# A change to a kernel

A Trainium2 kernel in raw Bass. Each change is traced through the code before it is run; then its result is given, and at the end why.

## The inputs

From the reference program:

~~~python
kernel_name = 'mk_decoder_postln_d1_seqx_r4_be1f2b'
~~~

The reference program's inputs, by name, type and shape:

~~~text
x: float32 [16, 128, 256]
ctx_1024: float32 [16, 128, 256]
L0_attn_Wq: float32 [256, 256]
L0_attn_bq: float32 [256]
L0_attn_Wk: float32 [256, 256]
L0_attn_bk: float32 [256]
L0_attn_Wv: float32 [256, 256]
L0_attn_bv: float32 [256]
L0_attn_Wo: float32 [256, 256]
L0_attn_bo: float32 [256]
L0_attn_ln_g: float32 [256]
L0_attn_ln_b: float32 [256]
L0_xattn_Wq: float32 [256, 256]
L0_xattn_bq: float32 [256]
L0_xattn_Wk: float32 [256, 256]
L0_xattn_bk: float32 [256]
L0_xattn_Wv: float32 [256, 256]
L0_xattn_bv: float32 [256]
L0_xattn_Wo: float32 [256, 256]
L0_xattn_bo: float32 [256]
L0_ffn_wg1: float32 [256, 64]
L0_ffn_bg1: float32 [64]
L0_ffn_wg2: float32 [64, 8]
L0_ffn_w_in: float32 [8, 256, 512]
L0_ffn_w_out: float32 [8, 512, 256]
~~~

## The kernel

This version passes the check below. Parts that the changes do not touch are left out, as marked.

~~~python
from contextlib import ExitStack
import numpy as np
import concourse.bass as bass
from concourse import mybir
f32 = mybir.dt.float32
f16 = mybir.dt.float16
bf16 = mybir.dt.bfloat16
ACT = mybir.ActivationFunctionType
ALU = mybir.AluOpType
AX = mybir.AxisListType
NB, S, D = 16, 128, 256
NH, DH = 16, 16
NE, HID, G = 8, 512, 64
P = 128
KC = D // P
HC = HID // P
WSCALE = 256.0
# ... lines 18 to 23 left out
HALVES = 2
TW = HALVES * P
UNITS = (2 * NB * S + NE * (P - 1)) // P
SMALL = NE + (UNITS - NE) % 2
BIG = (UNITS - SMALL) // HALVES
MAXT = BIG + SMALL
WHOLE = [-(-(2 * S * seen - NE * (TW - 1)) // TW) for seen in EDGE[1:]]
FULL, MID = WHOLE[0], WHOLE[-1]
NX = 7
NW = 5
CAP = NB * S + TW
RW = D + 8
# ... lines 36 to 42 left out
def decoder_layer(nc, x, ctx, wpack, rows, vecs, wg1, bg1, wg2, w_in, w_out, out):
# ... lines 44 to 46 left out
    with es:
# ... lines 48 to 75 left out
        QV = pair("QV", [P, 2 * D])
# ... lines 77 to 86 left out
        QKT = pair("QKT", [P, 2 * KC, P])
        ST = pair("ST", [P, KC, P])
        OT = pair("OT", [P, KC, P])
# ... lines 90 to 93 left out
        R = pair("R", [P, 2, D])
        R1, R2 = ([r[:, k, :] for r in R] for k in range(2))
        X1 = pair("X1", [P, D])
        X1T = pair("X1T", [P, KC, P])
        K2 = pair("K2", [P, KC, P])
        V2 = pair("V2", [P, NH, 32])
# ... lines 100 to 107 left out
        NT = pair("NT", [P, 2, KC, P])
        O2T = [t[:, 0, :, :] for t in NT]
        REC = sb("REC", [P, NB, RW])
        X2T = pair("X2T", [P, KC, P])
# ... lines 112 to 114 left out
        TX = [rows_all[:].rearrange("p b d -> p (b d)")[:, HALVES * RW * k:HALVES * RW * (k + 1)]
# ... lines 116 to 129 left out
        second = sb("second", [P, NB])
# ... lines 131 to 141 left out
        before = sb("before", [P, P], f16)
# ... lines 143 to 162 left out
        dest = sb("dest", [P, 2, NB], mybir.dt.int32)
# ... lines 164 to 167 left out
        gate = free[:, 216:216 + 4 * MAXT].rearrange("p (t v f) -> p t v f", v=2, f=HALVES)
# ... lines 169 to 187 left out
        HF = [scratch[:, 1024 * k:1024 * k + 1024].rearrange("p (h t) -> p h t", h=HC) for k in range(2)]
        HH = [t[:].bitcast(f16).rearrange("p (h t) -> p h t", h=HC) for t in QV]
        HL = [t[:].rearrange("p k d -> p (k d)").bitcast(f16).rearrange("p (h t) -> p h t", h=HC) for t in R]
        Y = [t[:].rearrange("p c t -> p (c t)").rearrange("p (f d) -> p f d", f=HALVES) for t in QKT]
# ... lines 192 to 196 left out
        bank = [es.enter_context(nc.psum_tensor(f"bank{i}", [P, 512], f32)) for i in range(8)]
        def chunks(t, n, w=P):
            return t[:, 0:n * w].rearrange("p (c w) -> p c w", c=n)
# ... lines 200 to 236 left out
        s_tld = [sem(f"s_tld{k}") for k in range(NX)]
        s_tT, s_tTh, s_tTl = sem("s_tT"), sem("s_tTh"), sem("s_tTl")
        s_wt = [sem(f"s_wt{k}") for k in range(NW)]
        s_y, s_tables = sem("s_y"), sem("s_tables")
        s_yld = [sem(f"s_yld{g}") for g in range(NB // GT)]
        s_blank = sem("s_blank")
        s_ewh, s_ewl, s_up, s_hf = sem("s_ewh"), sem("s_ewl"), sem("s_up"), sem("s_hf")
        s_hh, s_hl, s_dn = sem("s_hh"), sem("s_hl"), sem("s_dn")
        s_put = [[sem(f"s_put{k}{f}") for f in range(HALVES)] for k in range(2)]
# ... lines 246 to 255 left out
        def halves(t):
            return HALVES if t < BIG else 1
        def upto(t):
            return HALVES * min(t, BIG) + max(t - BIG, 0)
# ... lines 260 to 263 left out
        def split3(pe, dst, a_h, a_l, b_h, b_l, n=KC):
# ... lines 265 to 283 left out
        def _(sp):
# ... lines 285 to 307 left out
            sp.dma_start(rows_of(slice(NE * CAP, NE * CAP + TW)), blanks).then_inc(s_spare, 16)
# ... lines 309 to 325 left out
            def tile_load(t, first=None):
                if t >= NX:
                    sp.wait_ge(s_y, upto(t - NX + 1))
                if t == BIG:
                    sp.wait_ge(s_tables, NG + 2)
                n = halves(t)
                first = first_of(t) if first is None else first
                sp.dma_start(TX[t % NX][:, 0:n, :], rows_of(bass.ds(first, n * P), n)).then_inc(s_tld[t % NX], 16)
# ... lines 334 to 337 left out
            sp.wait_ge(s_tables, 1)
# ... lines 339 to 343 left out
            sp.wait_ge(s_tables, 2)
# ... lines 345 to 352 left out
            sp.wait_ge(s_tables, 3)
# ... lines 354 to 357 left out
            sp.wait_ge(s_tables, NG + 1)
            def tile_weights(t):
# ... lines 360 to 363 left out
                if k >= NW:
                    sp.wait_ge(s_dn, t - NW + 1)
# ... lines 366 to 378 left out
            for f in range(HALVES):
                for r in range(2):
                    sp.wait_ge(s_put[r][f], 16 * put_of(r, f))
# ... lines 382 to 391 left out
        def _(pool):
# ... lines 393 to 399 left out
            for p in range(2):
                pool.memset(NM[p][:], 0.0).then_inc(s_cst, 1)
                pool.memset(V2[p][:], 0.0).then_inc(s_cst, 1)
# ... lines 403 to 429 left out
            pool.iota(spare_i[:], [[TW, MAXT], [P, HALVES]], base=0, channel_multiplier=1).then_inc(s_cst, 1)
# ... lines 431 to 438 left out
            def norm(n, p, b, src, dst, signal):
# ... lines 440 to 442 left out
                pool.tensor_scalar(dst, src, mv[n][p][:, 0:1], rstd[n][p][:], ALU.subtract, ALU.mult).then_inc(signal, 1)
            def scatter(n):
# ... lines 445 to 448 left out
                pool.indirect_dma_start(bkt, bass.IndirectOffsetOnAxis(ap=dest[:, k, b:b + 1], axis=0), REC[:, b, :], None)\
                    .then_inc(s_scat[group(b)], 16)
            def emit(step, b, p, half):
                if step == "qs":
# ... lines 453 to 455 left out
                    pool.tensor_tensor(QS[p][:].rearrange("p (h d) -> p h d", h=NH),
                                       QV[p][:, 0:D].rearrange("p (h d) -> p h d", h=NH),
                                       qmax[p][:].unsqueeze(2).to_broadcast([P, NH, DH]),
                                       ALU.subtract).then_inc(s_qs, 1)
                if step == "qn":
                    pool.wait_ge(s_qrec, b + 1)
                    pool.tensor_tensor(QE[p][:].rearrange("p (h d) -> p h d", h=NH),
                                       QE[p][:].rearrange("p (h d) -> p h d", h=NH),
                                       qrec[p][:].unsqueeze(2).to_broadcast([P, NH, DH]),
                                       ALU.mult).then_inc(s_qn, 1)
# ... lines 466 to 472 left out
                if step == "pw0":
# ... lines 474 to 476 left out
                if step == "n1":
# ... lines 478 to 480 left out
                    norm(1, p, b, R1[p], X1[p][:], s_x1)
                if step == "x1b":
# ... lines 483 to 490 left out
                if step == "nr":
                    pool.wait_ge(s_cstb, 6)
                    pool.wait_ge(s_nt, b + 1)
                    pool.tensor_scalar(NT[p][:, 1, :, :], NT[p][:, 1, :, :], -1.0, 2.0, ALU.mult, ALU.add).then_inc(s_two, 1)
                    pool.wait_ge(s_two, b + 1)
                    pool.tensor_tensor(O2T[p], O2T[p], NT[p][:, 1, :, :], ALU.mult).then_inc(s_o2T, 1)
                if step in ("pw1", "pw2"):
                    power(int(step[-1]), p, b)
                if step == "n2":
                    norm(2, p, b, R2[p], REC[:, b, 0:D], s_x2)
                if step == "sc":
# ... lines 502 to 506 left out
                if step == "past_nat":
                    pool.wait_ge(s_nat, 4 * b + 4)
                if step == "past_pv":
                    pool.wait_ge(s_pv, 4 * b + 4)
                if step == "past_mT":
                    pool.wait_ge(s_mT, b + 1)
# ... lines 513 to 520 stand in the diff
                pool.wait_ge(s_home, t + 1)
                for f in range(halves(t)):
                    pool.wait_ge(s_y, upto(t) + f + 1)
                    pool.nop(nofuse=True)
                    pool.indirect_dma_start(parts, bass.IndirectOffsetOnAxis(ap=home[:, t, f:f + 1], axis=0),
                                            Y[t % 2][:, f, :], None).then_inc(s_put[t % 2][f], 16)
            for t in range(MAXT):
                put(t)
            def sum_of_choices(g):
                rows = slice(GT * g, GT * g + GT)
                pool.wait_ge(s_yld[g], 32)
                pool.tensor_tensor(rows_all[:, rows, :], PT[0][:, rows, :], PT[1][:, rows, :], ALU.add).then_inc(s_fadd, 1)
            for g in range(NB // GT):
                rows = slice(GT * g, GT * g + GT)
# ... lines 535 to 539 left out
        def _(act):
            act.preload_act_table_set("natural_log_exp_and_others")
            def weights_high(q):
                cols = (slice(0, 512), slice(512, 768), slice(768, 1280))[q]
                act.wait_ge(s_w_ld[q], 16)
                act.activation(wh[:, :, cols], stage[:, :, cols], ACT.Copy, scale=PSCALE).then_inc(s_wsp_h, 1)
            weights_high(0)
            def gate_hidden(lo, hi):
# ... lines 548 to 551 left out
                act.activation(pairs, pairs, ACT.Gelu,
                               bias=bg1_c[:], scale=2.0).then_inc(s_gg, 1)
            def copy(dst, src, signal, scale=1.0):
                act.activation(dst, src, ACT.Copy, scale=scale).then_inc(signal, 1)
            def tile_high(t):
                act.wait_ge(s_tT, t + 1)
                if t >= 2:
# ... lines 559 to 564 stand in the diff
                    if past(b, 2):
                        act.wait_ge(s_qv_ps, b - 1)
                        act.wait_ge(s_k_ps, b - 1)
                        act.wait_ge(s_kv_ps, b - 1)
                    copy(XCTh[p][:], chunks(bank[B_XC], 2 * KC), s_xcTh)
                if step == "wh":
                    weights_high(b)
                if step == "gw":
                    act.wait_ge(s_vec_ld, 16)
                    act.wait_ge(s_fold_ps, BO_PS)
                    for c in range(KC):
                        act.activation(wf[:, c, FO:FO + D], wf[:, c, FO:FO + D], ACT.Copy,
                                       scale=vec[:, VG + c:VG + c + 1]).then_inc(s_wo_fold, 1)
                if step == "ke":
# ... lines 579 to 582 left out
                    for c in range(KC):
                        act.activation(KE[p][:, c, :], bank[B_KK][:, c * P:(c + 1) * P], ACT.Exp,
                                       bias=knb[p][:, c:c + 1], scale=1.0 / PSCALE,
# ... lines 586 to 591 left out
                if step == "qkT":
# ... lines 593 to 595 left out
                    copy(QKT[p][:], chunks(bank[B_QK], 2 * KC), s_qkT)
                if step == "OT":
# ... lines 598 to 600 left out
                    copy(OT[p][:], chunks(bank[B_O], KC), s_oT)
                if step == "X1T":
# ... lines 603 to 605 left out
                    copy(X1T[p][:], chunks(bank[B_X1], KC), s_x1sb)
                if step == "K2":
# ... lines 608 to 610 left out
                    for c in range(KC):
                        act.activation(K2[p][:, c, :], bank[B_KV][:, c * P:(c + 1) * P], ACT.Identity,
                                       bias=vec[:, VK2 + c:VK2 + c + 1], scale=1.0 / PSCALE).then_inc(s_k2, 1)
                if step == "V2":
# ... lines 615 to 617 left out
                    copy(V2[p][:].rearrange("p (i q) w -> p i (q w)", q=2).rearrange("p i (x d) -> p i x d", d=DH)[:, :, 0:4:3, :],
                         bank[B_KV][:, D:2 * D].rearrange("p (i q d) -> p i q d", q=2, d=DH), s_v2, 1.0 / PSCALE)
                if step == "QM0":
# ... lines 621 to 623 left out
                    for q in range(2):
                        act.activation(QM[p][:, 0, q, :], bank[B_Q2][:, 0:P], ACT.Identity,
                                       bias=bq2m[:, q, 0:1], scale=mask2[:, q:q + 1]).then_inc(s_qm0, 1)
                if step == "MTc":
# ... lines 628 to 631 left out
                if step[:-1] == "ex":
# ... lines 633 to 636 left out
                    act.activation(EX[p][:, u, :, :], chunks(bank[SC_BANK[u]], 4), ACT.Exp, scale=DH ** -0.5)\
                       .then_inc(s_ex, 1)
                if step == "lns":
                    act.wait_ge(s_pv, 4 * b + 4)
                    act.activation(LS[p][:], bank[B_PV][:, D:2 * D].rearrange("p (c t) -> p c t", c=KC), ACT.Ln).then_inc(s_ln, 1)
                if step == "rec":
# ... lines 643 to 645 left out
                    act.activation(RS[p][:], LS[p][:], ACT.Exp, scale=-1.0).then_inc(s_rec, 1)
                if step == "gelu":
                    gate_hidden(EDGE[b], EDGE[b + 1])
                if step == "forth":
                    act.preload_act_table(ACT.Gelu)
                if step == "back":
                    act.preload_act_table_set("natural_log_exp_and_others")
                if step == "exps":
                    act.wait_ge(s_off, b + 1)
                    rows = slice(EDGE[b], EDGE[b + 1])
                    act.activation(LE[:, rows, :], L[:, rows, :], ACT.Exp).then_inc(s_le, 1)
                if step == "second":
                    act.wait_ge(s_gap, b + 1)
                    rows = slice(EDGE[b], EDGE[b + 1])
                    act.activation(second[:, rows], gap[:, rows], ACT.Exp).then_inc(s_second, 1)
                if step == "lcp":
                    act.wait_ge(s_l_ps, 1)
                    copy(LG[:].rearrange("p b e -> p (b e)"), LGP[0], s_lcp)
                if step == "pcp":
                    act.wait_ge(s_cnt_ps, 1)
# ... lines 666 to 671 stand in the diff
                        act.wait_ge(s_gh, b // 2)
                    copy(X2T[p][:], chunks(bank[B_X2], KC), s_x2sb)
                if step == "gcp" and b % 2:
                    act.wait_ge(s_gh, half + 1)
                    if b >= EARLY:
                        act.wait_ge(s_l_ps, 1)
                    copy(GG[:, half % (EARLY // 2), :], bank[B_GH][:, 0:P], s_gcp)
                if step == "ewh" and b >= 1:
                    e, q = (b - 1) // 2, (b - 1) % 2
                    act.wait_ge(s_ewld[q], 16 * (e + 1))
                    act.activation(EW_v[:, e, 0, q, :], EWF[q], ACT.Copy, scale=WSCALE).then_inc(s_ewh, 1)
            pipeline("XCTh:0 wh:1 XCTh:1 wh:2 qe:0 ke:0 gw:0 qkT:0 qe:1 ke:1 OT:0 K2:0 V2:0 XCTh:2 qkT:1 X1T:0 qe:2 ke:2 OT:1 QM0:0 ewh:1",
                     "ex0/4 ex1/4 ex2/4 ex3/4 XCTh/0 qkT/1 X2T/6 K2/2 X1T/2 MTc/3 V2/2 lns/4 rec/4 ewh/1 "
# ... lines 685 to 713 stand in the diff
            for f in range(HALVES):
                for r in range(2):
                    act.wait_ge(s_put[r][f], 16 * put_of(r, f))
            for g in range(NB // GT):
                act.dma_start(PT[1][:, GT * g:GT * g + GT, :],
                              parts[SPARE + NB * S:SPARE + 2 * NB * S].rearrange("(s b) d -> s b d", b=NB)[:, GT * g:GT * g + GT, :])\
                   .then_inc(s_yld[g], 16)
            for b in range(NB):
                if b % GT == 0:
                    act.wait_ge(s_fnm, b // GT + 1)
                act.activation(rows_all[:, b, :], rows_all[:, b, :], ACT.Identity, scale=frs[:, b:b + 1],
                               bias=fnm[:, b:b + 1]).then_inc(s_fy, 1)
        @block.vector
        def _(dve):
# ... lines 728 to 732 left out
            def weights_low(q):
                dve.wait_ge(s_wsp_h, q + 1)
                cols = (slice(0, 512), slice(512, 768), slice(768, 1280))[q]
                for c in range(KC):
                    dve.scalar_tensor_tensor(wl[:, c, cols], stage[:, c, cols], PSCALE, wh[:, c, cols],
                                             ALU.mult, ALU.subtract).then_inc(s_wsp_l, 1)
# ... lines 739 to 744 left out
            def wo_middle():
                dve.wait_ge(s_fold_ps, MEAN_PS)
                for c in range(KC):
                    dve.tensor_tensor(wf[:, c, FO:FO + D], wf[:, c, FO:FO + D], bank[B_AO][:, D:2 * D], ALU.subtract)\
                       .then_inc(s_folded, 1)
            def masks():
                dve.wait_ge(s_cstb, 6)
                small(dve.tensor_reduce(mask2[:], blockmask[:, 0:P:DH].rearrange("p (a q) -> p q a", q=2), AX.X, ALU.add))
                for q in range(2):
                    small(dve.tensor_scalar(bq2m[:, q, :], vec[:, VQ2:VQ2 + KC], mask2[:, q:q + 1], None, ALU.mult))
            def constants():
                dve.wait_ge(s_cstb, 12)
                small(dve.tensor_copy(along[:], along_i[:]))
                small(dve.tensor_scalar(steps[:], along[:], float(TW), None, ALU.mult))
                small(dve.tensor_scalar(ecap[:], along[:, 0:NE], float(CAP), None, ALU.mult))
                small(dve.tensor_scalar(down8[:], along[:, 0:NE], -1.0, float(NE), ALU.mult, ALU.add))
# ... lines 761 to 763 left out
            def stats(n, p, b, src):
# ... lines 765 to 772 left out
                dve.tensor_scalar(veps[n][p][:], mv[n][p][:, 1:2], grow, grow * EPS, ALU.mult, ALU.add).then_inc(s_ve[n], 1)
            groups = [slice(EDGE[g], EDGE[g + 1]) for g in range(NG)]
            def wide(t):
                return t.unsqueeze(2).to_broadcast([P, t.shape[1], NE])
            def choice(g, k):
# ... lines 778 to 789 left out
                small(dve.tensor_tensor(score[:, rows, :], score[:, rows, :],
                                        down8[:].unsqueeze(1).to_broadcast([P, n, NE]), ALU.mult))
                small(dve.tensor_reduce(mark, score[:, rows, :], AX.X, ALU.max))
                small(dve.tensor_tensor(sel[:, k, rows, :], score[:, rows, :], wide(mark), ALU.is_equal))
                if k == 0:
                    small(dve.scalar_tensor_tensor(rest[:, rows, :], sel[:, 0, rows, :], -1e30, logits, ALU.mult, ALU.add))
                    dve.tensor_tensor(L[:, rows, :], logits, wide(highest[:, 0, rows]), ALU.subtract).then_inc(s_off, 1)
                else:
                    dve.tensor_tensor(selh[:, rows, :], sel[:, 0, rows, :], sel[:, 1, rows, :], ALU.add).then_inc(s_sel, 1)
                    dve.tensor_tensor(gap[:, rows], highest[:, 1, rows], highest[:, 0, rows], ALU.subtract).then_inc(s_gap, 1)
            def first_gate(g):
# ... lines 801 to 804 left out
                small(dve.tensor_scalar(REC[:, rows, RG], lrec[:, rows], 1.0 / WSCALE, None, ALU.mult))
            def second_gate(g):
                rows = groups[g]
                dve.wait_ge(s_second, g + 1)
                dve.tensor_tensor(REC[:, rows, RG + 1], second[:, rows], REC[:, rows, RG], ALU.mult).then_inc(s_rec_ok, 1)
            def destinations(g):
# ... lines 811 to 819 left out
                small(dve.tensor_tensor(spick[:, :, rows, :], sel[:, :, rows, :],
                                        at_row[:, rows, :].unsqueeze(1).to_broadcast([P, 2, n, NE]), ALU.mult))
# ... lines 822 to 824 left out
                dve.tensor_copy(dest[:, :, rows], dest_f[:, :, rows]).then_inc(s_dest, 1)
# ... lines 826 to 831 left out
            def starts(first):
                small(dve.tensor_tensor(ahead[:], lower[:], ntile[:].unsqueeze(1).to_broadcast([P, NE, NE]), ALU.mult))
# ... lines 834 to 836 left out
            def tables_experts(lo, hi, n, hit):
# ... lines 838 to 841 left out
                small(dve.tensor_scalar(down_f[:, lo:hi], texp_f[:, lo:hi], -1.0, float(NE), ALU.mult, ALU.add))
                small(dve.tensor_scalar(texp[:, lo:hi], texp_f[:, lo:hi], float(NE - 1), None, ALU.min))
            def tables(lo, hi, part=None):
                n = hi - lo
                hit = passed[:, lo:hi, :] if lo else passed0[:]
                rows = halves(lo) * P
                if part != 1:
                    tables_experts(lo, hi, n, hit)
                if part == 0:
                    return
                small(dve.scalar_tensor_tensor(origin[:, 0:NE], start[:], -float(rows), ecap[:], ALU.mult, ALU.add))
                if lo:
                    small(dve.scalar_tensor_tensor(origin[:, 0:NE], used[:], float(TW), origin[:, 0:NE], ALU.mult, ALU.add))
                small(dve.tensor_tensor(hit, along[:, 0:NE + 1].unsqueeze(1).to_broadcast([P, n, NE + 1]),
                                        texp_f[:, lo:hi].unsqueeze(2).to_broadcast([P, n, NE + 1]), ALU.is_equal))
                small(dve.tensor_tensor(hit, hit,
                                        origin[:].unsqueeze(1).to_broadcast([P, n, NE + 1]), ALU.mult))
                small(dve.tensor_reduce(base_f[:, lo:hi], hit, AX.X, ALU.add))
                small(dve.scalar_tensor_tensor(base_f[:, lo:hi], along[:, lo:hi], float(rows), base_f[:, lo:hi],
                                               ALU.mult, ALU.add))
                dve.tensor_scalar(base[:, lo:hi], base_f[:, lo:hi], float(NE * CAP), None, ALU.min).then_inc(s_tables, 1)
            def take(limit):
                small(dve.tensor_scalar(room[:], start[:], -1.0, float(limit), ALU.mult, ALU.add))
                small(dve.tensor_scalar(room[:], room[:], 0.0, None, ALU.max))
                small(dve.tensor_tensor(room[:], room[:], ntile[:], ALU.min))
            def whole_tiles(g, part):
                first = WHOLE[g - 1] if g else 0
                if part == 0:
                    over_steps(total[:] if g else PLC[:, EARLY, :], 1, ALU.is_ge)
                    if g:
                        small(dve.tensor_tensor(ntile[:], ntile[:], used[:], ALU.subtract))
                    starts(first)
                if part in (1, 2):
                    tables(first, WHOLE[g], part - 1)
                if part == 3:
                    take(WHOLE[g])
                    if g:
                        small(dve.tensor_tensor(used[:], used[:], room[:], ALU.add))
                    else:
                        small(dve.tensor_copy(used[:], room[:]))
            def big_tiles(part):
                if part == 0:
                    whole_tiles(NG - 1, 3)
                    over_steps(total[:], 0, ALU.is_gt)
                if part == 1:
                    small(dve.tensor_copy(odd[:], ntile[:]))
                    small(dve.tensor_scalar(total[:], total[:], float(P), None, ALU.subtract))
                    over_steps(total[:], 0, ALU.is_gt)
                    small(dve.tensor_tensor(odd[:], odd[:], ntile[:], ALU.add))
                    small(dve.tensor_tensor(ntile[:], ntile[:], used[:], ALU.subtract))
                if part == 2:
                    starts(MID)
                    small(dve.tensor_scalar(start[:], start[:], float(BIG), None, ALU.min))
                    small(dve.tensor_scalar(room[:], start[:], -1.0, float(BIG), ALU.mult, ALU.add))
                    small(dve.tensor_tensor(ntile[:], ntile[:], room[:], ALU.min))
                    small(dve.tensor_tensor(big[:], used[:], ntile[:], ALU.add))
                if part == 3:
                    tables(MID, BIG, 0)
                if part == 4:
                    tables(MID, BIG, 1)
            def small_tiles(part):
                if part == 0:
                    small(dve.tensor_copy(used[:], big[:]))
                    small(dve.scalar_tensor_tensor(ntile[:], big[:], -2.0, odd[:], ALU.mult, ALU.add))
                    starts(BIG)
                if part == 1:
                    tables(BIG, MAXT, 0)
                if part == 2:
                    tables(BIG, MAXT, 1)
            def tables_of_round(t):
                if t < 5:
                    big_tiles(t)
                elif t < 8:
                    small_tiles(t - 5)
            def tile_low(t):
                dve.wait_ge(s_tTh, t + 1)
                if t >= 2:
                    dve.wait_ge(s_up, t - 1)
                n = halves(t) * P
                dve.tensor_tensor(TXl[t % 2][:, :, 0:n], chunks(bank[7 - t % 2], KC, n), TXh[t % 2][:, :, 0:n], ALU.subtract)\
                   .then_inc(s_tTl, 1)
            def whose(t):
                n = halves(t)
                rows = TX[t % NX][:, 0:n, :]
                small(dve.tensor_scalar(mine[:, 0:n, :], rows[:, :, RB:RB + 2], down_f[:, t:t + 1], None, ALU.is_equal))
                small(dve.tensor_tensor(picked[:, :, 0:n, :], rows[:, :, RG:RG + 4].rearrange("p f (v k) -> p v f k", v=2),
# ... lines 928 to 933 stand in the diff
                    dve.wait_ge(s_xcTh, b + 1)
                    dve.tensor_tensor(XCTl[p][:], chunks(bank[B_XC], 2 * KC), XCTh[p][:], ALU.subtract).then_inc(s_xcTl, 1)
                if step == "wl":
                    weights_low(b)
                if step == "bofold":
                    bo_fold()
# ... lines 940 to 945 left out
                if step == "qvsb":
# ... lines 947 to 952 left out
                    dve.scalar_tensor_tensor(QV[p][:], bank[B_QV][:, :], 1.0 / PSCALE, rowb[:, RQV:RQV + 2 * D],
                                             ALU.mult, ALU.add).then_inc(s_qv_sb, 1)
                if step == "kmax":
# ... lines 956 to 958 left out
                    dve.tensor_reduce(kmax[p][:], chunks(bank[B_KK], KC), AX.X, ALU.max).then_inc(s_km, 1)
                    dve.wait_ge(s_km, 2 * b + 1)
                    dve.scalar_tensor_tensor(kmax[p][:], kmax[p][:], 1.0 / PSCALE, vec[:, VK:VK + KC],
                                             ALU.mult, ALU.add).then_inc(s_km, 1)
# ... lines 963 to 965 left out
                    dve.tensor_tensor(knb[p][:], vec[:, VK:VK + KC], kmax[p][:], ALU.subtract).then_inc(s_knb, 1)
# ... lines 967 to 981 left out
                if step == "STm":
# ... lines 983 to 986 left out
                    for c in range(KC):
                        dve.scalar_tensor_tensor(ST[p][:, c, :], bank[B_ST][:, c * P:(c + 1) * P],
                                                 krec[p][:, c:c + 1], blockmask[:], ALU.mult, ALU.mult)\
                           .then_inc(s_st, 1)
                if step == "s0":
                    dve.wait_ge(s_o_ps, b + 1)
                    stats(0, p, b, bank[B_S0][:, 0:D])
                if step == "R1":
# ... lines 995 to 999 left out
                    dve.scalar_tensor_tensor(R1[p], bank[B_AO][:, 0:D], rstd[0][p][:], XB[p][:], ALU.mult, ALU.add)\
                       .then_inc(s_r1, 1)
                if step == "s1":
# ... lines 1003 to 1007 left out
                    stats(1, p, b, R1[p])
                if step == "QM1":
# ... lines 1010 to 1012 left out
                    for q in range(2):
                        dve.tensor_scalar(QM[p][:, 1, q, :], bank[B_Q2B][:, 0:P], mask2[:, q:q + 1],
                                          bq2m[:, q, 1:2], ALU.mult, ALU.add).then_inc(s_qm1, 1)
                if step[:-1] == "mx":
# ... lines 1017 to 1020 left out
                    dve.tensor_reduce(NM[p][:, u, 0:4], chunks(bank[NAT_BANK[u]], 4), AX.X, ALU.max,
                                      negate=True).then_inc(s_mx, 1)
                if step == "O2T":
# ... lines 1024 to 1026 left out
                    dve.tensor_tensor(NT[p][:].rearrange("p h c t -> p h (c t)"),
                                      bank[B_PV][:, :].rearrange("p (h n) -> p h n", h=2),
                                      RS[p][:].rearrange("p c t -> p (c t)").unsqueeze(1).to_broadcast([P, 2, D]),
                                      ALU.mult).then_inc(s_nt, 1)
                if step == "R2":
# ... lines 1032 to 1035 left out
                    dve.tensor_tensor(R2[p], bank[B_AO2][:, 0:D], XR[b % 4], ALU.add).then_inc(s_r2, 1)
                if step == "ewl" and b >= 1:
                    e, q = (b - 1) // 2, (b - 1) % 2
                    dve.wait_ge(s_ewh, b)
                    dve.scalar_tensor_tensor(EW_v[:, e, 1, q, :], EWF[q], WSCALE, EW_v[:, e, 0, q, :],
                                             ALU.mult, ALU.subtract).then_inc(s_ewl, 1)
                if step == "s2":
                    dve.wait_ge(s_r2, b + 1)
                    stats(2, p, b, R2[p])
                if step == "nr":
                    dve.wait_ge(s_nt, b + 1)
                    dve.tensor_scalar(NT[p][:, 1, :, :], NT[p][:, 1, :, :], -1.0, 2.0, ALU.mult, ALU.add).then_inc(s_two, 1)
                    dve.wait_ge(s_two, b + 1)
                    dve.tensor_tensor(O2T[p], O2T[p], NT[p][:, 1, :, :], ALU.mult).then_inc(s_o2T, 1)
                if step == "n1":
# ... lines 1051 to 1054 left out
                    dve.tensor_scalar(X1[p][:], R1[p], mv[1][p][:, 0:1], rstd[1][p][:], ALU.subtract, ALU.mult).then_inc(s_x1, 1)
                if step == "n2":
                    dve.wait_ge(s_rs[2], b + 1)
                    dve.wait_ge(s_x2, b)
                    dve.tensor_scalar(REC[:, b, 0:D], R2[p], mv[2][p][:, 0:1], rstd[2][p][:], ALU.subtract, ALU.mult).then_inc(s_x2, 1)
                if step in ("choice1", "choice2"):
                    choice(b, int(step[-1]) - 1)
                if step == "gate1":
                    first_gate(b)
                if step == "gate2":
                    second_gate(b)
                if step == "dest":
                    destinations(b)
                if step[:5] == "whole":
                    whole_tiles(int(step[5]), b)
                if step == "low":
# ... lines 1071 to 1128 stand in the diff
            def shift_rows(g):
                rows = slice(GT * g, GT * g + GT)
                dve.wait_ge(s_frs, g + 1)
                dve.scalar_tensor_tensor(fnm[:, rows], fmv[:, rows, 0], -1.0, frs[:, rows], ALU.mult, ALU.mult)\
                   .then_inc(s_fnm, 1)
            for g in range(NB // GT):
                rows = slice(GT * g, GT * g + GT)
# ... lines 1136 to 1151 left out
        def _(pe):
            def w(t, col, width):
                return lambda c: t[:, c, col:col + width]
            def feature_major(dst, col, th, tl):
                for f in range(KC):
                    last = split3(pe, dst[:, f * P:(f + 1) * P],
# ... lines 1158 to 1160 left out
            def token_major(dst, col, width, th, tl):
                return split3(pe, dst, lambda c: th[:, c, :], lambda c: tl[:, c, :],
                              w(wh, col, width), w(wl, col, width))
            def full(dst, a, b):
                for c in range(KC):
                    last = pe.matmul(dst, a(c), b(c), start=(c == 0), stop=(c == KC - 1))
                return last
            def turn(dst, src, n):
                for c in range(n):
                    last = pe.transpose(dst[:, c * P:(c + 1) * P], src(c), ident[:])
                return last
            def through(signal, each, part, at):
# ... lines 1173 to 1176 left out
                pe.wait_ge(signal, each * at + part)
# ... lines 1178 to 1181 left out
            def gate_logits(lo, hi, signal):
# ... lines 1183 to 1188 left out
                if signal:
                    last.then_inc(s_l_ps, 1)
            def count(dst, b, n, start, stop):
                return pe.matmul(dst.rearrange("p (r e) -> p r e", e=NE), ones[:], selh[:, b, :].unsqueeze(1).to_broadcast([P, n, NE]),
# ... lines 1193 to 1206 left out
            def rows32(u):
                return slice(32 * u, 32 * u + 32)
            def tile_turn(t):
                pe.wait_ge(s_tld[t % NX], 16 * (t // NX + 1))
                if t >= 2:
                    pe.wait_ge(s_tTl, t - 1)
                n = halves(t)
                for f in range(n):
                    for c in range(KC):
                        last = pe.transpose(bank[7 - t % 2][:, (c * n + f) * P:(c * n + f + 1) * P],
                                            TX[t % NX][:, f, c * P:(c + 1) * P], ident[:])
                last.then_inc(s_tT, 1)
            def expert_of(t):
                if t in WHOLE:
                    pe.wait_ge(s_tables, 2 + WHOLE.index(t))
                return pe.value_load(texp[0:1, t:t + 1], min_val=0, max_val=NE - 1)
            def of_expert(t, e, lo, part):
                return WT[(t - BIG) % NW][:, lo, part, :] if t >= BIG else EW_v[:, e, lo, part, :]
            def up(t, e, hs=range(HC)):
                pe.wait_ge(s_tTl, t + 1)
                if t >= 2:
                    pe.wait_ge(s_hf, upto(t - 1))
                    pe.wait_ge(s_hh, upto(t - 1))
                n = halves(t)
                hc = HC // n
                if t >= BIG:
                    pe.wait_ge(s_wt[(t - BIG) % NW], 16 * ((t - BIG) // NW + 1))
                wi_h, wi_l = (of_expert(t, e, lo, 0).rearrange("p (k h) -> p k h", k=KC) for lo in range(2))
                for h in hs:
                    last = split3(pe, bank[2 * (t % 2) + h // hc][:, h % hc * n * P:(h % hc + 1) * n * P],
                                  lambda c: wi_h[:, c, h * P:(h + 1) * P], lambda c: wi_l[:, c, h * P:(h + 1) * P],
                                  lambda c: TXh[t % 2][:, c, 0:n * P], lambda c: TXl[t % 2][:, c, 0:n * P])
# ... lines 1239 to 1245 stand in the diff
                    pe.wait_ge(s_y, upto(t - 1))
                wo_h, wo_l = (of_expert(t, e, lo, 1).rearrange("p (k d) -> p k d", k=HC) for lo in range(2))
                for h in range(HC):
                    for i, (a, b) in enumerate(((HH, wo_h), (HH, wo_l), (HL, wo_h))):
                        for f in range(n):
# ... lines 1251 to 1260 stand in the diff
                first = counted and b == 0
                if step == "xcT":
                    if first:
                        pe.wait_ge(s_cstb, 1)
                    pe.wait_ge(s_xld[p], 8 * b + 16 - 8 * p)
                    pe.wait_ge(s_cld[p], 8 * b + 16 - 8 * p)
# ... lines 1267 to 1270 left out
                    turn(bank[B_XC], lambda c: XC[p][:, c, :], 2 * KC).then_inc(s_xcT, 1)
# ... lines 1272 to 1306 left out
                if step == "kv2":
# ... lines 1308 to 1316 left out
                if step == "qk":
# ... lines 1318 to 1325 left out
                    turn(bank[B_QK], lambda c: QE[p][:, c * P:(c + 1) * P], KC)
                    turn(bank[B_QK][:, D:2 * D], lambda c: KE[p][:, c, :], KC).then_inc(s_qk_ps, 1)
                if step == "st":
# ... lines 1329 to 1337 left out
                if step == "oT":
# ... lines 1339 to 1351 left out
                if step == "ao":
# ... lines 1353 to 1359 left out
                    full(bank[B_AO][:, 0:D], lambda c: OT[p][:, c, :], lambda c: wf[:, c, FO:FO + D]).then_inc(s_ao_ps, 1)
                if step == "x1T":
# ... lines 1362 to 1366 left out
                    turn(bank[B_X1], lambda c: X1[p][:, c * P:(c + 1) * P], KC).then_inc(s_x1T, 1)
                if step == "q2":
# ... lines 1369 to 1377 left out
                    for f in range(KC):
                        last = full(bank[(B_Q2, B_Q2B)[f]][:, 0:P], lambda c: wf[:, c, FQ2 + f * P:FQ2 + (f + 1) * P],
                                    lambda c: X1T[p][:, c, :])
                    last.then_inc(s_q2_ps, 1)
                if step == "nat":
# ... lines 1383 to 1401 left out
                if step == "mT":
# ... lines 1403 to 1411 left out
                if step == "sc":
# ... lines 1413 to 1433 left out
                    for c in range(KC):
                        for u in range(4):
                            last = pe.matmul(bank[SC_BANK[u]][:, 2 * c * P:2 * (c + 1) * P], K2[p][rows32(u), c, :],
# ... lines 1437 to 1440 left out
                if step == "pv":
# ... lines 1442 to 1447 left out
                    for c in range(KC):
                        for q in range(2):
                            for u in range(4):
                                pe.matmul(bank[B_PV][rows32(u), c * P:(c + 1) * P], V2[p][:, 8 * c + 2 * u + q, :],
# ... lines 1452 to 1458 left out
                if step == "ao2":
# ... lines 1460 to 1464 left out
                    full(bank[B_AO2][:, 0:D], lambda c: O2T[p][:, c, :], lambda c: wf[:, c, FO2:FO2 + D]).then_inc(s_ao2, 1)
                if step == "x2T":
# ... lines 1467 to 1473 left out
                    turn(bank[B_X2], lambda c: REC[:, b, c * P:(c + 1) * P], KC).then_inc(s_x2T, 1)
                if step == "gh" and b % 2:
# ... lines 1476 to 1481 left out
                    for c in range(KC):
                        for q in range(2):
                            last = pe.matmul(bank[B_GH][G * q:G * q + G, 0:P], wg1_f[:, c, :], X2T[q][:, c, :],
                                             start=(c == 0), stop=(c == KC - 1))
                    last.then_inc(s_gh, 1)
                if step == "lg":
# ... lines 1488 to 1491 left out
                        pe.wait_ge(s_sel, b)
                    gate_logits(EDGE[b], EDGE[b + 1], True)
                if step == "cnt":
                    if b == 0:
                        pe.wait_ge(s_ex, 4 * 13)
# ... lines 1497 to 1533 stand in the diff
    a = {k: np.asarray(v) for k, v in inputs.items()}
    def chunked(m):
        return m.reshape(-1, P, m.shape[-1]).transpose(1, 0, 2)
    order = ["attn_Wq", "attn_Wv", "attn_Wk", "attn_Wo", "xattn_Wq", "xattn_Wk", "xattn_Wv", "xattn_Wo"]
    wpack = chunked(np.concatenate([a["L0_" + n].T for n in order], axis=1))
# ... lines 1539 to 1541 left out
    arrays = {
# ... lines 1543 to 1551 left out
        "w_out": a["L0_ffn_w_out"].reshape(NE, HC, P, D).transpose(0, 2, 1, 3),
# ... lines 1553 to 1561 left out
~~~

## The check

Each version is built for the chip and then run in the instruction-level simulator with its race detector on. The run must end, and the outputs must be finite and agree with the reference within bounds. A version can fail by a data race, a semaphore race, a deadlock, NaN or inf, wrong values, a read of memory that it has not written, or a refusal by the build. The simulator fills memory that was never written with NaN and refuses most reads of bytes that still belong to an earlier tile.

## Change 1, to the kernel above

~~~diff
--- before.py
+++ after.py
@@ -513,8 +513,8 @@
             pipeline("qs:0 xb:0 qn:0 qs:1 xb:1 qn:1 pw0:0 n1:0 qs:2 xb:2 x1b:0",
                      "pw0/2 qn/1 n1/2 xb/0 x1b/2 n2/5 nr/4 qs/0", emit,
                      "pw0:13 qn:14 n1:13 xb:15 x1b:13 n2:10 nr:11 qs:15 "
-                     "pw0:14 qn:15 n1:14 x1b:14 n2:11 sc:0 sc:1 nr:12 sc:2 pw0:15 sc:3 sc:4 "
-                     "pw1:15 sc:5 sc:6 x1b:15 pw2:12 sc:7 sc:8 sc:9 sc:10 sc:11 sc:12 pw2:13 sc:13 sc:14 sc:15 "
+                     "pw0:14 qn:15 n1:14 x1b:14 n2:11 nr:12 sc:0 sc:1 pw0:15 sc:2 sc:3 "
+                     "pw1:15 sc:4 sc:5 x1b:15 pw2:12 sc:6 sc:7 sc:8 sc:9 sc:10 sc:11 sc:12 pw2:13 sc:13 sc:14 sc:15 "
                      "pw2:14 sc:16 sc:17 sc:18 sc:19 pw2:15 "
                      "sc:20 sc:21 sc:22 sc:23 sc:24 sc:25 sc:26 sc:27 sc:28 sc:29 sc:30 sc:31")
             def put(t):
@@ -559,6 +559,17 @@
                     act.wait_ge(s_up, t - 1)
                 n = halves(t) * P
                 copy(TXh[t % 2][:, :, 0:n], chunks(bank[7 - t % 2], KC, n), s_tTh)
+            def hidden(t):
+                act.wait_ge(s_up, t + 1)
+                if t >= 2:
+                    act.wait_ge(s_hl, upto(t - 1))
+                    act.wait_ge(s_dn, t - 1)
+                n = halves(t)
+                hc = HC // n
+                for g in range(n):
+                    for dst, signal in ((HF, s_hf), (HH, s_hh)):
+                        act.activation(dst[t % 2][:, hc * g:hc * g + hc, 0:n * P], chunks(bank[2 * (t % 2) + g], hc, n * P),
+                                       ACT.Gelu, scale=2.0 / WSCALE).then_inc(signal, 1)
             def emit(step, b, p, half):
                 if step == "XCTh":
                     act.wait_ge(s_xcT, b + 1)
@@ -666,6 +677,8 @@
                     copy(PLC[:].rearrange("p b e -> p (b e)"), PLP[0], s_pcp)
                 if step == "high":
                     tile_high(b)
+                if step == "hid":
+                    hidden(b)
                 if step == "X2T":
                     act.wait_ge(s_x2T, b + 1)
                     if past(b, 2):
@@ -685,29 +698,14 @@
                           "gcp/6 OT/1 qe/0 ke/0 QM0/2", emit,
                      "ex0:11 ex1:11 ex2:11 ex3:11 XCTh:15 qkT:14 X2T:9 K2:13 X1T:13 MTc:12 V2:13 lns:11 rec:11 forth:0 gcp:9 gelu:0 OT:14 back:0 lcp:0 "
                      "qe:15 ke:15 QM0:13 "
-                     "ex0:12 ex1:12 ex2:12 ex3:12 qkT:15 exps:0 second:0 ewh:14 pcp:0 X2T:10 K2:14 X1T:14 MTc:13 V2:14 lns:12 rec:12 OT:15 "
+                     "ex0:12 qkT:15 ex1:12 ex2:12 ex3:12 exps:0 second:0 ewh:14 pcp:0 X2T:10 K2:14 X1T:14 MTc:13 V2:14 lns:12 rec:12 OT:15 "
                      "QM0:14 ewh:15 "
                      "ex0:13 ex1:13 ex2:13 ex3:13 K2:15 X2T:11 lns:13 rec:13 gcp:11 X1T:15 MTc:14 V2:15 ewh:16 QM0:15 "
                      "ex0:14 ex1:14 ex2:14 ex3:14 MTc:15 lns:14 rec:14 ex0:15 X2T:12 ex1:15 ex2:15 ex3:15 "
                      "X2T:13 lns:15 rec:15 forth:1 gcp:13 gelu:1 back:1 X2T:14 exps:1 second:1 X2T:15 forth:2 gcp:15 gelu:2 high:0 "
-                     "exps:2 second:2 high:1")
-            act.preload_act_table(ACT.Gelu)
-            def hidden(t):
-                act.wait_ge(s_up, t + 1)
-                if t >= 2:
-                    act.wait_ge(s_hl, upto(t - 1))
-                    act.wait_ge(s_dn, t - 1)
-                n = halves(t)
-                hc = HC // n
-                for g in range(n):
-                    for dst, signal in ((HF, s_hf), (HH, s_hh)):
-                        act.activation(dst[t % 2][:, hc * g:hc * g + hc, 0:n * P], chunks(bank[2 * (t % 2) + g], hc, n * P),
-                                       ACT.Gelu, scale=2.0 / WSCALE).then_inc(signal, 1)
-            hidden(0)
-            for t in range(MAXT):
-                if t == FULL - 1:
-                    tile_high(FULL)
-                if t + 2 < MAXT and t + 2 != FULL:
+                     "exps:2 second:2 high:1 forth:3 hid:0 high:2 hid:1 hid:2 high:3 high:4 hid:3")
+            for t in range(FULL, MAXT):
+                if t + 2 < MAXT:
                     tile_high(t + 2)
                 if t + 1 < MAXT:
                     hidden(t + 1)
@@ -928,6 +926,25 @@
                                         mine[:, 0:n, :].unsqueeze(1).to_broadcast([P, 2, n, 2]), ALU.mult))
                 small(dve.tensor_reduce(gate[:, t, :, 0:n], picked[:, :, 0:n, :], AX.X, ALU.add))
                 dve.tensor_tensor(home[:, t, 0:n], gate[:, t, 1, 0:n], spare_f[:, t, 0:n], ALU.max).then_inc(s_home, 1)
+            def hidden_low(t):
+                n = halves(t)
+                hc = HC // n
+                for g in range(n):
+                    part = slice(hc * g, hc * g + hc)
+                    dve.wait_ge(s_hf, upto(t) + g + 1)
+                    dve.wait_ge(s_hh, upto(t) + g + 1)
+                    if t >= 2:
+                        dve.wait_ge(s_dn, t - 1)
+                    dve.tensor_tensor(HL[t % 2][:, part, 0:n * P], HF[t % 2][:, part, 0:n * P], HH[t % 2][:, part, 0:n * P],
+                                      ALU.subtract).then_inc(s_hl, 1)
+            def gated(t):
+                dve.wait_ge(s_dn, t + 1)
+                for f in range(halves(t)):
+                    if t >= 2:
+                        dve.wait_ge(s_put[t % 2][f], 16 * (t // 2))
+                    dve.scalar_tensor_tensor(Y[t % 2][:, f, :], bank[4 + t % 2][:, f * D:(f + 1) * D],
+                                             gate[:, t, 0, f:f + 1], TX[t % NX][:, f, 0:D],
+                                             ALU.mult, ALU.add).then_inc(s_y, 1)
             def emit(step, b, p, half):
                 first = isinstance(b, int) and b == 0
                 if step == "XCTl":
@@ -1071,58 +1088,30 @@
                     tile_low(b)
                 if step == "whose":
                     whose(b)
+                if step == "hlow":
+                    hidden_low(b)
+                if step == "gated":
+                    gated(b)
+                if step == "round":
+                    tables_of_round(b)
             pipeline("XCTl:0 wl:1 consts:0 qvsb:0 qmax:0 kmax:0 bofold:0 XCTl:1 wl:2 qsum:0 krec:0 qvsb:1 qmax:1 kmax:1 womid:0 masks:0 STm:0 qsum:1 krec:1 s0:0 R1:0 s1:0 XCTl:2 STm:1 qvsb:2 qmax:2 kmax:2 qsum:2 krec:2 s0:1 R1:1 s1:1 QM1:0",
                      "mx0/3 mx1/3 mx2/3 mx3/3 XCTl/0 R2/5 s2/5 ewl/2 STm/1 O2T/4 qvsb/0 qmax/0 s0/1 kmax/0 "
                           "QM1/2 R1/1 qsum/0 s1/1 krec/0", emit,
                      "mx0:12 mx1:12 mx2:12 mx3:12 XCTl:15 R2:10 s2:10 ewl:13 STm:14 O2T:11 qvsb:15 qmax:15 s0:14 kmax:15 QM1:13 R1:14 "
                      "qsum:15 s1:14 krec:15 "
-                     "mx0:13 choice1:0 choice2:0 mx1:13 mx2:13 mx3:13 R2:11 s2:11 STm:15 dest:0 gate1:0 gate2:0 O2T:12 s0:15 ewl:14 "
-                     "QM1:14 R1:15 s1:15 "
+                     "mx0:13 choice1:0 mx1:13 choice2:0 R2:11 STm:15 s2:11 mx2:13 mx3:13 s0:15 O2T:12 QM1:14 R1:15 s1:15 "
+                     "dest:0 gate1:0 gate2:0 ewl:14 "
                      "mx0:14 n1:15 mx1:14 mx2:14 mx3:14 R2:12 s2:12 O2T:13 nr:13 QM1:15 whole0:0 n2:12 mx0:15 mx1:15 mx2:15 "
                      "mx3:15 R2:13 s2:13 ewl:15 O2T:14 nr:14 n2:13 ewl:16 R2:14 s2:14 whole0:1 whole0:2 whole0:3 O2T:15 nr:15 n2:14 R2:15 s2:15 "
                      "choice1:1 choice2:1 n2:15 dest:1 gate1:1 gate2:1 low:0 "
-                     "choice1:2 whole1:0 choice2:2 low:1 whole1:1 dest:2 gate1:2 gate2:2 whole1:2 whose:0 whose:1")
-            def hidden_low(t):
-                n = halves(t)
-                hc = HC // n
-                for g in range(n):
-                    part = slice(hc * g, hc * g + hc)
-                    dve.wait_ge(s_hf, upto(t) + g + 1)
-                    dve.wait_ge(s_hh, upto(t) + g + 1)
-                    if t >= 2:
-                        dve.wait_ge(s_dn, t - 1)
-                    dve.tensor_tensor(HL[t % 2][:, part, 0:n * P], HF[t % 2][:, part, 0:n * P], HH[t % 2][:, part, 0:n * P],
-                                      ALU.subtract).then_inc(s_hl, 1)
-            def gated(t):
-                dve.wait_ge(s_dn, t + 1)
-                for f in range(halves(t)):
-                    if t >= 2:
-                        dve.wait_ge(s_put[t % 2][f], 16 * (t // 2))
-                    dve.scalar_tensor_tensor(Y[t % 2][:, f, :], bank[4 + t % 2][:, f * D:(f + 1) * D],
-                                             gate[:, t, 0, f:f + 1], TX[t % NX][:, f, 0:D],
-                                             ALU.mult, ALU.add).then_inc(s_y, 1)
-            hidden_low(0)
-            whole_tiles(1, 3)
-            for t in range(MAXT):
-                if t == FULL - 1:
-                    tile_low(FULL)
-                    whose(FULL)
-                    gated(t)
-                    tile_low(FULL + 1)
-                    whose(FULL + 1)
-                    hidden_low(FULL)
-                    tables_of_round(t)
-                    continue
-                if t + 2 < MAXT and t + 2 != FULL:
+                     "choice1:2 whole1:0 choice2:2 low:1 hlow:0 whole1:1 dest:2 gate1:2 gate2:2 whole1:2 low:2 hlow:1 whose:0 gated:0 whose:1 whole1:3 whose:2 hlow:2 gated:1 whole2:0 whole2:1 whole2:2 "
+                     "round:0 low:3 round:1 whose:3 gated:2 low:4 whose:4 hlow:3 round:2")
+            for t in range(FULL, MAXT):
+                if t + 2 < MAXT:
                     tile_low(t + 2)
-                if t == 0:
-                    whole_tiles(2, 0)
                 if t + 1 < MAXT:
                     hidden_low(t + 1)
-                if t == 0:
-                    whole_tiles(2, 1)
-                    whole_tiles(2, 2)
-                if t + 2 < MAXT and t + 2 != FULL:
+                if t + 2 < MAXT:
                     whose(t + 2)
                 gated(t)
                 tables_of_round(t)
@@ -1239,7 +1228,6 @@
                 if HC - 1 in hs:
                     last.then_inc(s_up, 1)
             def down(t, e):
-                loaded = None
                 n = halves(t)
                 pe.wait_ge(s_hl, upto(t + 1))
                 if t >= 2:
@@ -1251,10 +1239,9 @@
                             last = pe.matmul(bank[4 + t % 2][:, f * D:(f + 1) * D], a[t % 2][:, h, f * P:(f + 1) * P],
                                              b[:, h, :], start=(h == 0 and i == 0 and f == 0),
                                              stop=(h == HC - 1 and i == 2 and f == n - 1))
-                    if h == 0 and t + 2 < BIG and t + 2 != FULL:
-                        loaded = expert_of(t + 2)
+                    if h == 0 and FULL - 1 <= t < BIG - 2:
+                        held[t + 2] = expert_of(t + 2)
                 last.then_inc(s_dn, 1)
-                return loaded
             held = {}
             def emit(step, b, p, half):
                 counted = isinstance(b, int)
@@ -1497,37 +1484,32 @@
                     counts(b)
                 if step == "turn":
                     tile_turn(b)
+                if step == "expert":
+                    pe.wait_ge(s_tables, 1)
+                    held[b] = expert_of(b)
                 if step == "upa":
-                    pe.wait_ge(s_tables, 1)
                     pe.wait_ge(s_ewl, 2 * NE)
-                    held[b] = expert_of(b)
                     up(b, held[b], range(0, HC // 2))
                 if step == "upb":
                     up(b, held[b], range(HC // 2, HC))
+                if step == "down":
+                    down(b, held[b])
                 if step == "cntpre":
                     counts_of_earlier(b)
             pipeline("xcT:0 qv:0 kk:0 xcT:1 bo:0 bo2:0 qv:1 kk:1 qk:0 mean:0 kv2:0 st:0 oT:0 ao:0 xcT:2 qk:1 st:1 qv:2 kk:2 x1T:0 oT:1 ao:1 q2:0 kv2:1 nat:0",
                      "xcT/0 qk/1 ao2/5 x1T/2 x2T/6 pv/4 mT/3 st/1 qv/0 gh/6 oT/1 kk/0 q2/2 ao/1 sc/3 nat/2 "
                          "kv2/1", emit,
                      "xcT:15 qk:14 ao2:10 x1T:13 x2T:9 pv:11 gh:9 mT:12 st:14 qv:15 oT:14 kk:15 lg:0 q2:13 ao:14 sc:12 nat:13 qk:15 kv2:14 "
-                     "ao2:11 x1T:14 cnt:0 x2T:10 pv:12 mT:13 st:15 oT:15 q2:14 ao:15 sc:13 nat:14 kv2:15 "
+                     "ao2:11 x1T:14 cnt:0 st:15 x2T:10 oT:15 pv:12 mT:13 q2:14 ao:15 sc:13 nat:14 kv2:15 "
                      "x2T:11 ao2:12 pv:13 gh:11 mT:14 x1T:15 q2:15 sc:14 nat:15 ao2:13 pv:14 mT:15 sc:15 x2T:12 ao2:14 x2T:13 pv:15 "
-                     "cntpre:1 gh:13 ao2:15 lg:1 x2T:14 cnt:1 x2T:15 gh:15 turn:0 cntpre:2 lg:2 upa:0 cnt:2 turn:1 upb:0")
-            e, e_next = held[0], expert_of(1)
-            for t in range(MAXT):
-                if t == FULL - 1:
-                    tile_turn(FULL)
-                    e_next = expert_of(FULL)
-                    e_after = down(t, e)
-                    tile_turn(FULL + 1)
-                    up(FULL, e_next)
-                    e, e_next = e_next, e_after
-                    continue
-                if t + 2 < MAXT and t + 2 != FULL:
+                     "cntpre:1 gh:13 ao2:15 lg:1 x2T:14 cnt:1 x2T:15 gh:15 turn:0 cntpre:2 expert:0 lg:2 upa:0 upb:0 turn:1 cnt:2 expert:1 "
+                     "turn:2 upa:1 upb:1 expert:2 down:0 upa:2 upb:2 down:1 turn:3 expert:3 down:2 turn:4 upa:3 upb:3")
+            for t in range(FULL, MAXT):
+                if t + 2 < MAXT:
                     tile_turn(t + 2)
                 if t + 1 < MAXT:
-                    up(t + 1, e_next)
-                e, e_next = e_next, down(t, e)
+                    up(t + 1, held.get(t + 1))
+                down(t, held.get(t))
 def kernel(**inputs):
     import concourse.bacc as bacc
     from concourse.bass_utils import run_bass_kernel_spmd
~~~

### Trace

1. Hunks, in order.
 - Pool epilogue: `nr:12` moves ahead of `sc:0 sc:1`. `pw0:15` now follows `sc:1`, and the later `sc` steps shift.
 - ACT: `hidden` moves above `emit` and gains step `hid`. It touches banks 0-3, HF, HH, s_hf and s_hh.
 - ACT epilogue: `ex0:12 qkT:15 ex1:12`, then `forth:3 hid:0 high:2 ... hid:3`. The loop starts at FULL.
 - DVE: `hidden_low`, `gated` and `round` become steps, touching HL, Y, s_hl, s_y and the tables.
 - DVE epilogue: `dest:0 gate1:0 gate2:0` moves from before `O2T:12` to after `s1:15`. `hlow:0` enters before `dest:2`. The loop starts at FULL.
 - PE: `down` stores into `held`. Steps `expert` and `down` are added. `st:15` and `oT:15` move earlier, `upb:0 turn:1` goes before `cnt:2`, and the loop starts at FULL.

2. Constants. UNITS = (4096+1016)//128 = 39, SMALL = 8+31%2 = 9, BIG = 15 and MAXT = 24. With the `lg:0` step after `gh:9`, `lg:1` after `gh:13` and `lg:2` after `gh:15`, the edges read as 10, 14, 16. WHOLE is then [3, 7, 9] and FULL = 3. The last value checks: ceil((4096-2040)/256) = 9.

3. Are all tiles covered on each engine?
 - PE turns 0-4, ups 0-3 and downs 0-2 stand in the epilogue. The loop at t=3 does turn 5, up 4, down 3, and at t=23 only down 23.
 - ACT has high 0-4 and hid 0-3. At t=3 it adds high 5 and hidden 4.
 - DVE has low 0-4, hlow 0-3, whose 0-4, gated 0-2 and round 0-2. At t=3 it adds low 5, hlow 4, whose 5, gated 3 and round 3.
 No tile is missed or repeated.

4. Is `held[t]` set before use? Steps set 0, 1, 2 and 3. `if h == 0 and FULL - 1 <= t < BIG - 2` sets 4 at t=2 and 14 at t=12. For t >= 15 `of_expert` takes WT and ignores `e`, so `held.get` returning None does no harm. expert_of(3) waits s_tables >= 2, met by `whole1:2`; expert_of(7), in down(5), waits for 3, met by `whole2:2`. This closes.

5. Can the expert part cycle?
 - `hlow:0` needs s_hf 1 and 2 from `hid:0`, which needs s_up 1 from `upb:0`. PE now has that before `cnt:2`, so it does not depend on `choice2:2`.
 - `hid:0` stands behind `second:2`, whose s_gap comes from `choice2:2`, ahead of `hlow:0` on DVE.
 - `down:0` waits s_hl >= 2 from `hlow:0`. `upa:2` waits s_tTl >= 3 (`low:2`) and s_hf >= 2.
 - `gated:0` waits s_dn >= 1. `down:1` waits s_hl >= 4 from `hlow:1`, earlier on DVE. `down:2` waits s_hl >= 6 from `hlow:2` and s_y >= 2 from `gated:0`.
 - `low:4` needs turn 4 through `high:4`; turn 4 waits s_tTl >= 3. `hlow:3` needs up 3, which waits s_tTl >= 4 from `low:3`.
 Every link points backward, and the tail has no cycle.

6. Does `down:0` hit a bank that `dest:2` still reads? It writes all 512 columns of bank 4, and its only wait, s_hl >= 2, can now pass before `dest:2`. The bank of the group 2 counts is in lines left out. The passing order lets turns write 6 and 7 and ups write banks 1, 2 and 3 without waiting for `dest:2`, which leaves 4 or 5 as likely. A race is possible here, not shown.

7. Does the earlier `upb:0 turn:1` disturb group 2 logits? They write banks 1 and 6 before the s_sel wait of `cnt:2`. The logits bank is left out as well, so this stays open.

8. The tail of attention: do the moved `dest:0` and the Pool order agree? The new DVE order is `... STm:15 s2:11 mx2:13 mx3:13 s0:15 O2T:12 QM1:14 R1:15 s1:15 dest:0 gate1:0 gate2:0`. The new Pool order is `n1:14 x1b:14 n2:11 nr:12 sc:0 sc:1 pw0:15 sc:2 sc:3`.
 - `R1:15` reads `rstd[0][p]` in `scalar_tensor_tensor(R1[p], bank[B_AO][:, 0:D], rstd[0][p][:], XB[p][:], ...)`. For b=15, p=1, that value comes from the statistics of `s0:15`: `stats` leaves `veps` and s_ve[0].
 - The inverse root is Pool's `power`. `pw1` and `pw2` call `power(int(step[-1]), p, b)`, and `pw0` is the corresponding n=0 step. Its body is left out, but it runs once per b, as `s0` and `R1` do, and no other printed step produces rstd[0].
 - So `R1:15` must wait for Pool `pw0:15`.

9. Can Pool reach `pw0:15`? In front stand `sc:0` and `sc:1`. `scatter` issues an indirect DMA with offsets `dest[:, k, b:b + 1]` and source `REC[:, b, :]`.
 - `dest` for group 0 is written only by `dve.tensor_copy(dest[:, :, rows], dest_f[:, :, rows]).then_inc(s_dest, 1)` in `destinations(0)`, which is `dest:0`. The gate columns of REC come from `gate1:0` and `gate2:0`, the latter raising s_rec_ok.
 - The scatter's wait lines are left out, yet the read needs the wait on Pool. The Trainium skill's DMA page says that DMA engines do not wait on semaphores; the wait is on the issuing sequencer. Pool's whole stream is therefore held at `sc:0`.

10. The circle, by hand. Pool at `sc:0` waits for `dest:0`. DVE reaches `dest:0` only after `R1:15`. `R1:15` waits for the rstd[0] signal of `pw0:15`. Pool issues `pw0:15` only after `sc:0` and `sc:1`. The VectorE queue is strict FIFO by the PSUM page of the Trainium skill, and a blocked wait holds what follows.
 Did the earlier order have this? There DVE ran `dest:0 gate1:0 gate2:0` right after `STm:15`, before `O2T:12 ... R1:15`, so Pool's `sc:0 sc:1 ... sc:2 pw0:15` could proceed. The diff moved the DVE side behind `R1:15` while leaving `pw0:15` behind two scatters. `nr:12` before `sc:0` matches the earlier `O2T:12` and does not break the circle.

11. Could an earlier count meet the wait at `R1:15`? `pw0:14` precedes it on Pool, but a threshold of b+1 = 16 cannot be met by 15 increments. A looser wait would let R1 read rstd of b=13 in the same slot, which the passing version could not have tolerated.

12. Weighing. The circle of steps 8-10 does not depend on timing and is met before any expert tile finishes. The possible bank 4 conflict of step 6 comes much later. The forecast is that Pool and DVE stop against each other, with PE and ACT starving behind them. The remaining doubt is the left-out bodies of `pw0` and `scatter`.

Verdict before the run: it deadlocks (chance of passing: 7 in 100).

### Result

The version deadlocked.

~~~text
DeadlockException: Deadlock detected!
simulate(): machine quiescent with 5 timeline(s) still parked — deadlock:
  Core 0: DVE waits for PL, PL waits for DVE.
  Core 0: DVE is stuck at I-4230 (EventSemaphore, just before kernel.py:1017): s_rs0 (Sem154) is 15 and must be >= 16. PL I-1354 (TensorTensor, kernel.py:438) would add 1, but comes 7 instructions after I-1342, where PL is stuck.
  Core 0: PL is stuck at I-1342 (EventSemaphore, just before kernel.py:449): s_rec_ok (Sem200) is 0 and must be >= 1. DVE I-4256 (TensorTensor, kernel.py:807) would add 1, but comes 15 instructions after I-4230, where DVE is stuck; 2 more instructions would add to it.
  Core 0: PE is stuck at I-8434 (EventSemaphore, just after kernel.py:1423): s_r1 (Sem157) is 15 and must be >= 16. DVE I-4231 (TensorScalarPtr, kernel.py:1017) would add 1, but comes 1 instruction after I-4230, where DVE is stuck.
  Core 0: ACT is stuck at I-2643 (EventSemaphore, just before kernel.py:623): s_kv_ps (Sem162) is 15 and must be >= 16. PE I-8474 (Matmult, kernel.py:267) would add 1, but comes 38 instructions after I-8434, where PE is stuck.
  Core 0: SP is stuck at I-160 (DMACopy, kernel.py:320): s_ewl (Sem235) is 13 and must be >= 14. DVE I-4258 (TensorScalarPtr, kernel.py:1057) would add 1, but comes 16 instructions after I-4230, where DVE is stuck; 2 more instructions would add to it.
~~~

## Trying a fix

Step 10 found this circle. DVE at `R1:15` needs s_rs0 at 16, holding 15; Pool's `pw0:15` would add it. Pool at `sc:0` needs s_rec_ok at 1, holding 0; DVE's `gate2:0` would add it. Pool must issue `pw0:15` before `sc:0`.

~~~diff
--- before.py
+++ after.py
@@ -514,5 +514,5 @@
                      "pw0/2 qn/1 n1/2 xb/0 x1b/2 n2/5 nr/4 qs/0", emit,
                      "pw0:13 qn:14 n1:13 xb:15 x1b:13 n2:10 nr:11 qs:15 "
-                     "pw0:14 qn:15 n1:14 x1b:14 n2:11 nr:12 sc:0 sc:1 pw0:15 sc:2 sc:3 "
+                     "pw0:14 qn:15 n1:14 x1b:14 n2:11 nr:12 pw0:15 sc:0 sc:1 sc:2 sc:3 "
                      "pw1:15 sc:4 sc:5 x1b:15 pw2:12 sc:6 sc:7 sc:8 sc:9 sc:10 sc:11 sc:12 pw2:13 sc:13 sc:14 sc:15 "
                      "pw2:14 sc:16 sc:17 sc:18 sc:19 pw2:15 "
~~~

`pw0:15` then needs only `s0:15`, and `nr:12` only `O2T:12`; both stand before `R1:15` on DVE. `R1:15` can pass, DVE reaches `gate2:0`, and the scatters follow. `pw1:15` still stands before `n1:15` needs it. The remaining risk is what the deadlock hid: `turn:1` and `upb:0` before `cnt:2`, and `down:0` on bank 4 beside `dest:2`, whose banks are in left-out lines. Chance of passing: 64 in 100.

The patched version passed the check.

The pass confirms that the circle is gone and that no other deadlock or reported race lay behind it; the patched version was not run on a chip. The patch cures the fault and gives up only the place of `sc:0 sc:1` ahead of `pw0:15`. The forecast's "`nr:12` only `O2T:12`" leaves out that `nr` also waits for `s_cstb` 6; `nr:11`, earlier on Pool, has the same wait, so it holds up nothing here. That `pw0:15` needs only `s0:15` guesses at left-out lines.

## Why change 1 failed

The rule, from code and message: an engine parked at a wait reaches none of its later increments. The waits are real semaphore waits in the program, and the PSUM page of the Trainium skill calls the VectorE queue strict FIFO, so a chip would hang too (not run). Before the change Pool also had scatters ahead of `pw0:15`; DVE protected them by running `dest:0 gate1:0 gate2:0` before `R1:15`.

The trace in hindsight. The forecast of the trace was right, and steps 8 to 10 decided it. Step 10 says "Pool at `sc:0` waits for `dest:0`"; the reported wait is on s_rec_ok, raised by `gate2:0`, two steps later on DVE, which step 9 had named. Steps 8, 9 and 11 rested on the left-out bodies of `power`, `scatter` and the `R1` waits; the message confirms both thresholds. The counts of steps 2 to 4 recompute. Steps 6 and 7 were left open on unprinted banks. The patched version keeps the same `down:0`, `upb:0` and `turn:1` places, so its pass shows no conflict that the check reports there. The pass also bears out step 5.

To carry over. When steps are reordered in one engine's stream, list for each moved producer the other engine's wait on it, and check that no increment needed before the producer's new place stands behind that wait.
